# Two-layer transformer block with routed experts, compressed memory and slot attention

A Trainium2 kernel in Tile, and a series of changes to it. Each change is traced through the code, then its result is given.

Layer 0 normalises eight groups of 512 tokens, sends each token's row to two of eight experts by indirect scatter into `layer0.xsorted`, and runs the experts on 128-row tiles whose weights are picked by register offsets. Attention over 64 slots per batch follows, and layer 1 routes again, adding expert results into `sums` by accumulating scatter. PE, Activation and DVE run in code order under `tc.manual_schedule`, while generators such as `setup`, `compress`, `route_group` and `tile_table` are stepped by hand to interleave their instructions. One large tile, `big`, holds residuals, keys, values and scratch in turn. Tile derives all semaphores from the accesses it traces, except between the scatters, zero fills and fetches that the code declares disjoint.

## The inputs

The reference program's inputs, by name, type and shape:

~~~text
x: float32 [4, 1024, 256]
ctx_1024: float32 [4, 64, 256]
L0_xattn_conv_w: float32 [4, 256, 256]
L0_xattn_conv_b: float32 [256]
L0_ffn_routing_W: float32 [8, 256]
L0_ffn_expert_bias: float32 [8]
L0_ffn_sW1: float32 [256, 128]
L0_ffn_sb1: float32 [128]
L0_ffn_sW2: float32 [128, 256]
L0_ffn_sb2: float32 [256]
L0_ffn_rW1: float32 [8, 256, 128]
L0_ffn_rb1: float32 [8, 128]
L0_ffn_rW2: float32 [8, 128, 256]
L0_ffn_rb2: float32 [8, 256]
L1_xattn_Wq: float32 [256, 1024]
L1_xattn_bq: float32 [1024]
L1_xattn_Wk: float32 [256, 1024]
L1_xattn_bk: float32 [1024]
L1_xattn_Wv: float32 [256, 1024]
L1_xattn_bv: float32 [1024]
L1_xattn_Wo: float32 [1024, 256]
L1_xattn_bo: float32 [256]
L1_ffn_Wr: float32 [256, 8]
L1_ffn_W1: float32 [8, 256, 384]
L1_ffn_W2: float32 [8, 384, 256]
L1_ffn_W3: float32 [8, 256, 384]
~~~

## The kernel

This version passes the check below. Parts that the changes do not touch are left out, as marked.

~~~python
import math
from contextlib import ExitStack
import concourse.bass as bass
import concourse.tile as tile
from concourse import mybir
from concourse._compat import with_exitstack
from concourse.masks import make_identity
F32 = mybir.dt.float32
I32 = mybir.dt.int32
AF = mybir.ActivationFunctionType
ALU = mybir.AluOpType
AX = mybir.AxisListType
P = 128
B, T, D = 4, 1024, 256
NC = D // P
S = 64
GT = 4
GN = GT * P
E, GATE = 8, 32
CONV = 512
RATE = 4
COMP = S // RATE
HEADS, HD = 16, 64
HP = HEADS // 2
HK = HEADS * S
HID = 384
NH = HID // P
EPS = 1e-5
OFF_M, OFF_VO = 0, NC * HK
OFF_W3, OFF_W2, EXPERT = NC * HID, 2 * NC * HID, 2 * NC * HID + NH * D
HEAD, HALF = 5, GT * D
SLOT = max(OFF_VO + HP * D, 2 * EXPERT)
SLOTS = HEAD * HALF + (B - 1) * SLOT
TAIL = SLOTS + OFF_VO + HP * D
WHY = "worked out from counts, which cannot leave these bounds"
N = B * T
CAP = N + P
TILES = (2 * N + E * (P - 1)) // P
SPARE = TILES - 2 * N // P
EARLY0, SEEN0 = 48, 7
EARLY, SEEN = 24, 5
FINAL = TILES - EARLY
ROWS = E * CAP + SPARE * P
EXTRA = (0, 4)
# ... lines 45 to 74 left out
):
    nc = tc.nc
    const = ctx.enter_context(tc.tile_pool(name="const", bufs=1))
    bigpool = ctx.enter_context(tc.tile_pool(name="big", bufs=1))
    small = ctx.enter_context(tc.tile_pool(name="small", bufs=2))
    ps_mm = ctx.enter_context(tc.tile_pool(name="ps_mm", bufs=6, space=bass.MemoryType.PSUM))
    ps_o = ctx.enter_context(tc.tile_pool(name="ps_o", bufs=2, space=bass.MemoryType.PSUM))
    route = ctx.enter_context(tc.tile_pool(name="route", bufs=1))
    w0_stack = ctx.enter_context(ExitStack())
    wpool = w0_stack.enter_context(tc.tile_pool(name="w0", bufs=1))
    a_stack, tiles_stack = ExitStack(), ExitStack()
    xn0 = w0_stack.enter_context(tc.tile_pool(name="xn0", bufs=3))
    work0 = a_stack.enter_context(tc.tile_pool(name="work0", bufs=2))
    big = bigpool.tile([P, TAIL + (2 * B - HEAD) * HALF], F32, tag="big", name="big")
    def att(b, lo, n, parts=slice(None)):
        at = HEAD * HALF + b * SLOT + lo
        return big[parts, at : at + n]
    def spare(b, lo, n):
        return att(b, OFF_VO + lo, n)
    class Scratch:
        def __init__(self, b):
            self.b, self.at = b, 0
        def tile(self, shape, dtype, tag, name):
            dims = dict(zip("abc", shape[1:]))
            ap = spare(self.b, self.at, math.prod(dims.values()))[: shape[0]]
            self.at += math.prod(dims.values())
            return ap.rearrange(f"p ({' '.join(dims)}) -> p {' '.join(dims)}", **dims)
    def mm_tile(name):
        return ps_mm.tile([P, GN], F32, tag="mm", name=name)
    def o_tile(name):
        return ps_o.tile([P, D], F32, tag="o", name=name)
    def half_batch(g):
        at = g * HALF if g < HEAD else TAIL + (g - HEAD) * HALF
        return big[:, at : at + HALF].rearrange("p (j d) -> p j d", d=D)
    xres = [[half_batch(2 * b + h) for h in range(2)] for b in range(B)]
    rows = x.rearrange("b (h j p) d -> b h p j d", h=2, p=P)
    xs_tiles = {}
    def load_group(b, h):
        xs = work0.tile([P, GT, D], F32, tag="xs", name=f"xs_{b}_{h}", bufs=3)
        lo, end = (COMP, CONV) if h == 0 else (CONV + S, T)
        full = (GT - 1) * P
        nc.sync.dma_start(xs[:, : GT - 1, :], x[b, lo : lo + full, :].rearrange("(j p) d -> p j d", p=P))
        nc.sync.dma_start(xs[: end - lo - full, GT - 1, :], x[b, lo + full : end, :])
        if h == 1:
            nc.sync.dma_start(xs[P - S :, GT - 1, :], mem[b])
        nc.sync.dma_start(xres[b][h], rows[b, h])
        xs_tiles[b, h] = xs
    l0_order = [(b, 1) for b in range(B)] + [(b, 0) for b in range(B)]
    for k in range(3):
        load_group(*l0_order[k])
    w1_0 = wpool.tile([P, E, NC, P], F32, tag="w1_0", name="w1_0")
    w2_0 = wpool.tile([P, E, D], F32, tag="w2_0", name="w2_0")
    b2_0 = wpool.tile([P, E, D], F32, tag="b2_0", name="b2_0")
    sw1 = work0.tile([P, NC, P], F32, tag="sw1", name="sw1", bufs=1)
    sw2 = work0.tile([P, D], F32, tag="sw2", name="sw2", bufs=1)
    sb2_w = work0.tile([P, 2, D], F32, tag="sb2_w", name="sb2_w", bufs=1)
    b1_c = work0.tile([P, E + 1], F32, tag="b1_c", name="b1_c", bufs=1)
    sb1_c = b1_c[:, E:]
    rw_0 = work0.tile([P, NC, GATE], F32, tag="rw_0", name="rw_0", bufs=1)
    nc.vector.memset(rw_0, 0.0)
    eb_0 = work0.tile([P, E], F32, tag="eb_0", name="eb_0", bufs=1)
    nc.scalar.dma_start(rw_0[:, :, :E], routing_wT.rearrange("(c p) e -> p c e", p=P))
    nc.scalar.dma_start(eb_0, expert_bias.partition_broadcast(P))
    nc.scalar.dma_start(b1_c, b1T)
    nc.scalar.dma_start(sw1, sW1.rearrange("(c p) f -> p c f", p=P))
    nc.scalar.dma_start(sw2, sW2)
    nc.vector.memset(sb2_w, 0.0)
    for k in range(2):
        nc.scalar.dma_start(sb2_w[:1, k, :], sb2.unsqueeze(0))
    ident = const.tile([P, P], F32, tag="ident", name="ident")
    make_identity(nc, ident)
    neg_half = const.tile([P, 2 * GT], F32, tag="neg_half", name="neg_half")
    nc.gpsimd.memset(neg_half, -0.5)
    half_c = const.tile([P, 2 * B * GT * 2], F32, tag="half_c", name="half_c")
    nc.gpsimd.memset(half_c, 0.5)
    before = const.tile([P, E, E], F32, tag="before", name="before")
# ... lines 151 to 153 left out
    wr_1 = const.tile([P, NC, GATE], F32, tag="wr_1", name="wr_1")
    nc.vector.memset(wr_1, 0.0)
    nc.scalar.dma_start(wr_1[:, :, :E], Wr.rearrange("(c p) e -> p c e", p=P))
    bo_bc = const.tile([P, D], F32, tag="bo_bc", name="bo_bc")
    nc.scalar.dma_start(bo_bc, bo.partition_broadcast(P))
    ones = const.tile([P, P], F32, tag="ones", name="ones")
    nc.gpsimd.memset(ones, 1.0)
    tri = const.tile([P, P], F32, tag="tri", name="tri")
# ... lines 162 to 165 left out
    cap_c = const.tile([P, GT, E], F32, tag="cap_c", name="cap_c")
    for e in range(E):
        nc.gpsimd.memset(cap_c[:, :, e : e + 1], float(e * CAP))
    tile_i = const.tile([P, TILES], I32, tag="tile_i", name="tile_i")
    nc.gpsimd.iota(tile_i, [[1, TILES]], base=0, channel_multiplier=0)
    tile_n = const.tile([P, TILES], F32, tag="tile_n", name="tile_n")
    nc.gpsimd.tensor_copy(tile_n, tile_i)
    even_i = const.tile([P, N // P], I32, tag="even_i", name="even_i")
    nc.gpsimd.iota(even_i, [[2, N // P // 2], [0, 2]], base=2, channel_multiplier=0)
    even_n = const.tile([P, N // P], F32, tag="even_n", name="even_n")
    nc.gpsimd.tensor_copy(even_n, even_i)
    row_i = const.tile([P, 1], I32, tag="row_i", name="row_i")
    nc.gpsimd.iota(row_i, [[0, 1]], base=0, channel_multiplier=1)
    row_n = const.tile([P, 1], F32, tag="row_n", name="row_n")
    nc.gpsimd.tensor_copy(row_n, row_i)
    token_i = const.tile([P, 2 * B, GT], I32, tag="token_i", name="token_i")
    nc.gpsimd.iota(token_i.rearrange("p g j -> p (g j)"), [[P, 2 * B * GT]], base=0, channel_multiplier=1)
    token_n = const.tile([P, 2 * B, GT], F32, tag="token_n", name="token_n")
    nc.gpsimd.tensor_scalar(token_n, token_i, 1.0, None, ALU.add)
    pool_order, scatters = [], []
    def ln_begin(src, parts, name):
        stats = small.tile([P, GT, 6], F32, tag="stats", name=f"stats_{name}")
        mv = small.tile([P, GT, 2], F32, tag="mv", name=f"mv_{name}", bufs=4)
        ve = small.tile([P, GT], F32, tag="ve", name=f"ve_{name}", bufs=4)
        rstd = small.tile([P, GT], F32, tag="rstd", name=f"rstd_{name}", bufs=4)
# ... lines 191 to 199 left out
    def ln_end(dst, src, parts, name, state, on_act=False):
        mv, rstd = state
        n = len(parts)
        if on_act:
            shift = small.tile([P, GT], F32, tag="shift", name=f"shift_{name}", bufs=4)
# ... lines 205 to 210 left out
        for j, p in enumerate(parts):
            nc.vector.tensor_scalar(
                dst[:p, j, :], src[:p, j, :], mv[:p, j, 0:1], rstd[:p, j : j + 1], ALU.subtract, ALU.mult
            )
    def layernorm(dst, src, parts, name):
        ln_end(dst, src, parts, name, ln_begin(src, parts, name))
    def transposed(xn, name, pool, tag="xnT", bufs=None):
        xnT = pool.tile([P, NC, GN], F32, tag=tag, name=f"xnT_{name}", bufs=bufs)
        for c in range(NC):
            tr = mm_tile(f"tr_{name}_{c}")
            for j in range(GT):
                nc.tensor.transpose(tr[:, j * P : (j + 1) * P], xn[:, j, c * P : (c + 1) * P], ident)
            nc.scalar.copy(xnT[:, c, :], tr)
        return xnT
    def gate_products(xnT, w, name):
# ... lines 226 to 235 left out
        turned = small.tile([P, P], F32, tag="gl", name=f"glT_{name}", bufs=1)
        nc.scalar.copy(turned, ps)
        return turned
    def gate_logits(turned, name):
        ps = o_tile(f"lg_{name}")[:, :P]
        nc.tensor.transpose(ps, turned, ident)
        return ps.rearrange("p (j e) -> p j e", e=GATE)[:, :, :E]
    def top2(a, name, each, fine=False):
        gt = small.tile([P, GT, E, E], F32, tag="gt", name=f"gt_{name}", bufs=1)
        eq = small.tile([P, GT, E, E], F32, tag="eq", name=f"eq_{name}", bufs=1)
        sel = small.tile([P, GT, E], F32, tag="sel", name=f"sel_{name}")
# ... lines 247 to 259 left out
    def unordered(inst, group, other=None):
        tc.declare_no_dep(inst.ins, group=group, reason="disjoint rows")
        if other:
            tc.declare_no_dep(inst.ins, group=other, reason="disjoint rows")
        tc.add_to_no_dep_group(group, inst.ins)
    class Layer:
# ... lines 266 to 292 left out
        def zero_spare(self):
            for k in range(SPARE):
                self.zero_rows(E * CAP + k * P)
        def keep(self, shape, name, dtype=F32):
            return self.pool.tile(shape, dtype, tag=f"{name}{self.n}", name=f"{name}{self.n}")
        def zero_rows(self, at, pads=None):
            rows = self.xsorted[at : at + P, :] if isinstance(at, int) else self.xsorted[bass.ds(at, P), :]
            parts = [(rows, self.zero)]
            if pads is not None:
                parts = [(rows[:, :D], self.zero[:, :D]), (rows[:, D:], pads)]
            for dst, src in parts:
                unordered(nc.sync.dma_start(dst, src), f"scatter{self.n}", f"fetch{self.n}")
    def route_group(layer, g, lg, xn, name, fine=False):
        each = layer.choice[:, g]
        sel = yield from top2(lg, name, each, fine)
        yield
        cum = small.tile([P, GT, E], F32, tag="cum", name=f"cum_{name}")
        total = layer.keep([P, E], f"taken_{g}_")
        taken = layer.taken[-1]
        nc.vector.tensor_copy(cum[:, 0, :], taken)
        for j in range(GT):
            nc.vector.tensor_tensor(cum[:, j + 1, :] if j < GT - 1 else total, cum[:, j, :], sel[:, j, :], ALU.add)
        layer.taken.append(total)
        if fine:
            yield
        l2 = small.tile([P, GT, 2, E], F32, tag="l2", name=f"l2_{name}", bufs=1)
        nc.vector.tensor_tensor(l2, each, lg.unsqueeze(2).to_broadcast([P, GT, 2, E]), ALU.mult)
        nc.vector.tensor_reduce(layer.logit[:, g], l2, AX.X, ALU.add)
        if layer.n:
            yield
        ps = o_tile(f"rank_{name}")[:, : GT * E]
        nc.tensor.matmul(ps, tri, sel.rearrange("p j e -> p (j e)"), start=True, stop=False)
        nc.tensor.matmul(ps, ones, cum.rearrange("p j e -> p (j e)"), start=False, stop=True)
        yield
        place = small.tile([P, GT, E], F32, tag="place", name=f"place_{name}")
        nc.vector.tensor_tensor(place, ps.rearrange("p (j e) -> p j e", e=E), cap_c, ALU.add)
        mine = small.tile([P, GT, 2, E], F32, tag="mine", name=f"mine_{name}", bufs=1)
        nc.vector.tensor_tensor(mine, each, place.unsqueeze(2).to_broadcast([P, GT, 2, E]), ALU.mult)
        nc.vector.tensor_reduce(layer.row_of[:, g], mine, AX.X, ALU.add)
        slot = small.tile([P, GT, 2], I32, tag="slot", name=f"slot_{name}", bufs=3)
        nc.vector.tensor_copy(slot, layer.row_of[:, g])
        yield
        for j in range(GT):
            with tc.issue_after(pool_order[-1].ins):
                for k in range(2):
                    dma = nc.gpsimd.indirect_dma_start(
                        out=layer.xsorted,
                        out_offset=bass.IndirectOffsetOnAxis(ap=slot[:, j, k : k + 1], axis=0),
                        in_=xn[:, j, : D + layer.extra],
                        in_offset=None,
                    )
                    unordered(dma, f"scatter{layer.n}", f"fetch{layer.n}")
                    scatters.append(dma)
            yield
    def gather(layer, g, half, pool):
        ys = []
        for j in (2 * half, 2 * half + 1):
            for k in range(2):
                y = pool.tile([P, D], F32, tag="yk", name=f"yk{layer.n}_{g}{j}{k}", bufs=8)
                with tc.issue_after(pool_order[-1].ins):
                    nc.gpsimd.indirect_dma_start(
                        out=y,
# ... lines 355 to 360 left out
    def combine(layer, g, ys):
        xg = xres[g // 2][g % 2]
        for j, k, y in ys:
            nc.vector.scalar_tensor_tensor(
                xg[:, j, :], y, layer.weight[:, g, j, k : k + 1], xg[:, j, :], ALU.mult, ALU.add
            )
    layer0 = Layer(0, [e * NC * P for e in range(E)], route, spare(2, 6 * D, D + EXTRA[0]))
    def expert_weights():
        lastrow = spare(1, 0, E * P).rearrange("p (e f) -> p e f", e=E)
        nc.sync.dma_start(lastrow, rW1[:, D - 1, :].partition_broadcast(P))
        for c in range(NC):
            nc.sync.dma_start(w1_0[:, :, c, :], rW1[:, c * P : (c + 1) * P, :].rearrange("e p f -> p e f"))
        tr = o_tile("b1r")[:E, :P]
        nc.tensor.transpose(tr, b1_c[:, :E], ident)
        b1r = spare(1, E * P, P)[:E]
        nc.scalar.copy(b1r, tr)
        yield
        nc.sync.dma_start(w2_0, rW2.rearrange("e p d -> p e d"))
        nc.sync.dma_start(b2_0, rb2.partition_broadcast(P))
        with tc.issue_after(pool_order[-1].ins):
            for c in range(NC):
                nc.gpsimd.tensor_tensor(w1_0[:, :, c, :], w1_0[:, :, c, :], lastrow, ALU.subtract)
            nc.gpsimd.dma_start(w1_0[P - 1 :, :, NC - 1, :], b1r)
    def l0_stats(src, parts, name):
        stats = small.tile([P, GT, 6], F32, tag="stats", name=f"stats_{name}")
        mv = small.tile([P, GT, 2], F32, tag="mv", name=f"mv_{name}", bufs=4)
        if min(parts) < P:
            nc.vector.memset(mv, 0.0)
        for j, p in enumerate(parts):
            nc.vector.bn_stats(stats[:p, j, :], src[:p, j, :])
            nc.vector.bn_aggr(mv[:p, j, :], stats[:p, j, :])
        return mv
    def l0_powers(mvs, name):
        n = len(mvs)
        ve = small.tile([P, 2, GT], F32, tag="ve2", name=f"ve_{name}", bufs=3)
        rstd = small.tile([P, 2, GT], F32, tag="rstd2", name=f"rstd_{name}", bufs=3)
# ... lines 397 to 402 left out
    def memory_parts(i):
        return [P] * (GT - 1) + [P - COMP if l0_order[i][1] == 0 else P - S]
    def l0_gate(i, xn, xnT):
        turned = gate_products(xnT, rw_0, f"a{i}")
        ps = mm_tile(f"h_a{i}")
        for c in range(NC):
            nc.tensor.matmul(ps, sw1[:, c, :], xnT[:, c, :], start=(c == 0), stop=(c == NC - 1))
        sig = work0.tile([P, GN], F32, tag="sig", name=f"sig_a{i}")
        nc.scalar.activation(sig, ps, AF.Sigmoid, bias=sb1_c)
        ready[0, i] = (xn, gate_logits(turned, f"a{i}"), ps, sig)
    def l0_route(i):
        b, h = l0_order[i]
        xn, gl, ps, sig = ready.pop((0, i))
        lg = small.tile([P, GT, E], F32, tag="lg", name=f"lg_a{i}")
        nc.vector.tensor_tensor(lg, gl, eb_0.unsqueeze(1).to_broadcast([P, GT, E]), ALU.add)
        hT = work0.tile([P, GN], F32, tag="hT", name=f"hT_a{i}")
# ... lines 419 to 436 left out
    def l0_weights():
# ... lines 438 to 440 left out
        na, g, s, z, q = (small.tile([P, n], F32, tag=t, name=f"{t}_w", bufs=1) for t in ("na", "g", "s", "z", "q"))
# ... lines 442 to 454 left out
    def load_values(tab, i, n, top, engines):
        _, vals = nc.values_load_multi_w_load_instructions(
            tab[:, i : i + n], engines=engines, min_val=0, max_val=top, skip_runtime_bounds_check_because=WHY
        )
        return {i + k: v for k, v in enumerate(vals)}
    PE, DVE, SP = mybir.EngineType.PE, mybir.EngineType.DVE, mybir.EngineType.SP
    ACT = mybir.EngineType.Activation
    def l0_tiles(pool):
        first, offset = layer0.first, layer0.offset
        step = 8
        rows, offs = {}, {}
        w1 = w1_0.rearrange("p e c f -> p (e c f)")
        w2 = w2_0.rearrange("p e d -> p (e d)")
        b2 = b2_0.rearrange("p e d -> p (e d)")
        pairs = [range(i, min(i + 2, TILES)) for i in range(0, TILES, 2)]
        def load(tab, i, top, engines, values):
            if i % step == 0 and i < TILES:
                n = min(step, TILES - i)
                values.update(load_values(tab, i, n, top, engines))
        def fetch(q):
            i = pairs[q][0]
            load(first, i, ROWS - P, [SP], rows)
            load(offset, i, layer0.last_off, [DVE, ACT], offs)
            xt = pool.tile([P, 2, D], F32, tag="xt", name=f"xt0_{q}", bufs=5)
            for k, i in enumerate(pairs[q]):
                dma = nc.sync.dma_start(xt[:, k, :], layer0.xsorted[bass.ds(rows[i], P), :])
                if i < EARLY0:
                    tc.add_to_no_dep_group("fetch0", dma.ins)
            return xt
        def weights(q):
            w = pool.tile([P, 2, NC * P], F32, tag="w", name=f"w0_{q}", bufs=3)
            for k, i in enumerate(pairs[q]):
                src = w1[:, bass.ds(offs[i], NC * P)]
                if k:
                    nc.vector.tensor_copy(w[:, k, :], src)
                else:
                    nc.scalar.copy(w[:, k, :], src)
            return w
        def turn(q, xt):
            n = len(pairs[q])
            tr = mm_tile(f"xtr0_{q}")
            for k in range(n):
                for c in range(NC):
                    at = (k * NC + c) * P
                    nc.tensor.transpose(tr[:, at : at + P], xt[:, k, c * P : (c + 1) * P], ident)
            xT = pool.tile([P, 2, NC, P], F32, tag="xT", name=f"xT0_{q}", bufs=3)
            nc.scalar.copy(xT[:, :n].rearrange("p k c t -> p (k c t)"), tr[:, : n * D])
            return xT
        def up(q, xT, w):
            n = len(pairs[q])
            ps = mm_tile(f"h0_{q}")[:, : n * P]
            for k in range(n):
                for c in range(NC):
                    nc.tensor.matmul(
                        ps[:, k * P : (k + 1) * P],
                        w[:, k, c * P : (c + 1) * P],
# ... lines 511 to 513 left out
                    )
            sig = pool.tile([P, 2 * P], F32, tag="usig", name=f"usig0_{q}")
            uT = pool.tile([P, 2 * P], F32, tag="uT", name=f"uT0_{q}", bufs=3)
            nc.scalar.activation(sig[:, : n * P], ps, AF.Sigmoid)
            nc.vector.tensor_tensor(uT[:, : n * P], ps, sig[:, : n * P], ALU.mult)
            return uT
        def out_(q, uT):
            n = len(pairs[q])
            po = mm_tile(f"yo0_{q}")
            y = pool.tile([P, 2, D], F32, tag="y", name=f"y0_{q}", bufs=3)
            for k, i in enumerate(pairs[q]):
                nc.tensor.matmul(
                    po[:, k * D : (k + 1) * D],
                    uT[:, k * P : (k + 1) * P],
                    w2[:, bass.ds(at_pe[i], D)],
                    start=True,
                    stop=True,
                )
            for k, i in enumerate(pairs[q]):
                nc.vector.tensor_tensor(y[:, k, :], po[:, k * D : (k + 1) * D], b2[:, bass.ds(offs[i], D)], ALU.add)
            at = pairs[q][0] * P
            dst = layer0.ysorted[at : at + n * P, :].rearrange("(k p) d -> p k d", p=P)
            nc.sync.dma_start(dst, y[:, :n, :])
# ... lines 537 to 544 left out
        for q in range(last + 1):
# ... lines 546 to 553 left out
            if q > 0:
                load(offset, 2 * q, layer0.last_off, [PE], at_pe)
            if q + 2 < last:
                xTs[q + 2] = turn(q + 2, xts.pop(q + 2))
            if q >= ahead:
                yield
    def project(ctxT, w, bT, dst, name):
        for pr in range(HP):
            ps = mm_tile(f"{name}_{pr}")[:, :D]
            for c in range(NC):
                nc.tensor.matmul(
                    ps, w[:, c, pr * P : (pr + 1) * P], ctxT[:, c, :], start=(c == 0), stop=(c == NC - 1)
                )
            nc.scalar.activation(dst[:, pr, :], ps, AF.Identity, bias=bT[:, pr : pr + 1])
            yield
    def setup_keys(pool, ctxT, wk, wq, biases):
        kT = pool.tile([P, HP, B * S], F32, tag="kvT", name="kT")
        yield from project(ctxT, wk, biases[:, 1, :], kT, "k")
        last = pool.tile([P, HP, 1], F32, tag="last", name="last")
        nc.vector.tensor_copy(last, wq[:, :, D - 1 :])
        nc.vector.tensor_tensor(
            wq[:, :, : D - 1], wq[:, :, : D - 1], last.to_broadcast([P, HP, D - 1]), ALU.subtract
        )
        nc.vector.tensor_copy(wq[:, :, D - 1 :], biases[:, 0, :].unsqueeze(2))
        slots = big[:, HEAD * HALF : HEAD * HALF + B * SLOT].rearrange("p (b n) -> p b n", b=B)
        for pr in range(0, HP, 2):
            for part in range(NC):
                off = OFF_M + part * HK
                for hh in range(2):
                    at = slice(hh * HD, (hh + 1) * HD)
                    ps = mm_tile(f"m_{pr}_{part}_{hh}")
                    for g in range(2):
                        w = wq[at, pr + g, part * P : (part + 1) * P]
                        nc.tensor.matmul(
                            ps[:, g * B * S : (g + 1) * B * S], w, kT[at, pr + g, :], start=True, stop=True
                        )
                    src = ps.rearrange("p (g b s) -> p g b s", g=2, b=B)
                    heads = slots[:, :, off + pr * P : off + (pr + 2) * P]
                    dst = heads.rearrange("p b (g h s) -> p g h b s", g=2, h=2)[:, :, hh]
                    nc.scalar.mul(dst, src, HD**-0.5)
                yield
    def setup_values(pool, ctxT, wv, wo, biases):
        vT = pool.tile([P, HP, B * S], F32, tag="kvT", name="vT")
        yield from project(ctxT, wv, biases[:, 2, :], vT, "v")
        for b in (B - 1, 1, 0, 2):
            if b == 0:
                yield "v"
            for pr in range(0, HP, 2):
                for hh in range(2):
                    at = slice(hh * HD, (hh + 1) * HD)
                    ps = mm_tile(f"vo_{b}_{pr}_{hh}")
                    for g in range(2):
                        nc.tensor.matmul(
                            ps[at, g * D : (g + 1) * D],
                            vT[at, pr + g, b * S : (b + 1) * S],
                            wo[at, pr + g, :],
                            start=True,
                            stop=True,
                        )
                    dst = att(b, OFF_VO + pr * D, 2 * D, at)
                    if pr + hh == 0:
                        nc.vector.tensor_tensor(dst[:, :D], ps[at, :D], bo_bc[at, :], ALU.add)
                        nc.vector.tensor_copy(dst[:, D:], ps[at, D:])
                    else:
                        nc.scalar.copy(dst, ps[at, :])
                if b in (B - 1, 1):
                    yield
            if b not in (B - 1, 1):
                yield
    def at_prep(pool, b, h):
        name = f"b{b}{h}"
        xg = xres[b][h]
        xn = pool.tile([P, GT, D], F32, tag="xn", name=f"xn_{name}", bufs=1)
        state = ln_begin(xg, [P] * GT, name)
        yield
        ln_end(xn, xg, [P] * GT, name, state)
        nc.vector.memset(xn[:, :, D - 1 :], 1.0)
        yield
        ready[1, b, h] = transposed(xn, name, pool)
    def at_scores(pool, b, h, j, before):
        name = f"{b}{h}{j}"
        xnT = ready[1, b, h]
        L = pool.tile([P, HEADS, S], F32, tag="L", name=f"L_{name}", bufs=4)
        mx = small.tile([P, HEADS], F32, tag="mx", name=f"mx_{name}", bufs=4)
        sm = small.tile([P, HEADS], F32, tag="sm", name=f"sm_{name}", bufs=4)
# ... lines 639 to 664 left out
    def at_normalise(L, sm):
        nc.vector.reciprocal(sm, sm)
        nc.vector.tensor_tensor(L, L, sm.unsqueeze(2).to_broadcast([P, HEADS, S]), ALU.mult)
    def at_turn(pool, b, h, j, L):
        name = f"{b}{h}{j}"
        pT = pool.tile([P, HP, P], F32, tag="pT", name=f"pT_{name}")
# ... lines 671 to 692 left out
            def part(lo, k, f):
                at = places[n] + i * EXPERT + lo
                return big[:, at : at + k * f].rearrange("p (c f) -> p c f", f=f)
# ... lines 696 to 698 left out
    def l1_route(pool, b, h, fine):
# ... lines 700 to 702 left out
        xn = pool.tile([P, GT, D + layer1.extra], F32, tag="xnr", name=f"xnr_{name}")
        state = ln_begin(xg, [P] * GT, name)
        nc.sync.dma_start(sums[g * GN : (g + 1) * GN, :].rearrange("(j p) d -> p j d", p=P), xg)
        yield
        ln_end(xn[:, :, :D], xg, [P] * GT, name, state)
        yield
        xnT = transposed(xn, name, pool, "xnrT", 1)
        yield
        turned = gate_products(xnT, wr_1, name)
# ... lines 712 to 714 left out
        lg = small.tile([P, GT, E], F32, tag="lg", name=f"lg_{name}")
        nc.vector.tensor_copy(lg, gl)
        scatter = route_group(layer1, g, lg, xn, name, fine)
        for k in range(4 if fine else 2):
            next(scatter)
            if fine and k < 2:
                yield
        ex, lk = xn[:, :, D:], layer1.logit[:, g]
        w = small.tile([P, GT, 2], F32, tag="w", name=f"w_{name}")
        nc.vector.tensor_tensor(w[:, :, 1], lk[:, :, 1], lk[:, :, 0], ALU.subtract)
        yield
        nc.scalar.activation(w[:, :, 1], w[:, :, 1], AF.Exp)
        next(scatter)
        yield
        next(scatter)
        nc.vector.tensor_copy(ex[:, :, 0].bitcast(I32), token_i[:, g])
        nc.vector.tensor_copy(ex[:, :, 1], layer1.row_of[:, g, :, 0])
        nc.vector.tensor_scalar(w[:, :, 0], w[:, :, 1], 1.0, None, ALU.add)
        nc.vector.reciprocal(w[:, :, 0], w[:, :, 0])
        nc.vector.tensor_tensor(ex[:, :, 2], w[:, :, 1], w[:, :, 0], ALU.mult)
        nc.vector.tensor_tensor(ex[:, :, 3], w[:, :, 0], ex[:, :, 2], ALU.subtract)
        yield from scatter
    def tile_table(layer, pool, early=False):
# ... lines 738 to 741 left out
        count = pool.tile([P, E], F32, tag="count", name="count")
        nc.vector.tensor_copy(count, ps)
        layer.count = count
        if not (early or layer.n):
            behind_f = pool.tile([1, E], F32, tag="behind_f", name="behind_f")
# ... lines 747 to 761 left out
        for lo, n, full in sections:
            done = layer.done
            if done is not None:
                left = pool.tile([P, E], F32, tag="left", name="left")
# ... lines 766 to 768 left out
            tiles_of = pool.tile([P, E], F32, tag=f"tiles_of{full}", name="tiles_of")
            more = pool.tile([P, E, N // P], F32, tag="more", name="more")
# ... lines 771 to 784 left out
            begins = pool.tile([P, E], F32, tag=f"begins{full}", name="begins")
            upto = pool.tile([P, E, E], F32, tag="upto", name="upto")
# ... lines 787 to 790 left out
            skip = pool.tile([P, E], F32, tag=f"skip{full}", name="skip")
# ... lines 792 to 797 left out
            if full:
                room = pool.tile([P, E], F32, tag="room", name="room")
# ... lines 800 to 810 left out
        for lo, n, tiles_of, begins, skip, done in reversed(lookups):
            ends = pool.tile([parts, E], F32, tag="ends", name="ends")
            nc.vector.tensor_tensor(ends, begins[:parts], tiles_of[:parts], ALU.add)
            past = pool.tile([parts, n, E], F32, tag="past", name="past")
# ... lines 815 to 822 left out
            prod = pool.tile([parts, n, E], F32, tag="prod", name="prod")
            tab = pool.tile([parts, n], F32, tag="tab", name="tab")
# ... lines 825 to 835 left out
            off = pool.tile([1, n], F32, tag="off", name="off")
# ... lines 837 to 844 left out
        bound = pool.tile([P, E], F32, tag="bound", name="bound")
        delta = pool.tile([P, E], F32, tag="delta", name="delta")
# ... lines 847 to 851 left out
        moved = pool.tile([P, k, E], F32, tag="moved", name="moved")
        sums = []
        for i, v in enumerate((bound, delta, layer.shift)):
            at = pool.tile([P, k], F32, tag=f"at{i}", name="at")
            nc.vector.tensor_tensor(
                moved,
                layer.choice.rearrange("p g j k e -> p (g j k) e"),
                v.unsqueeze(1).to_broadcast([P, k, E]),
                ALU.mult,
            )
# ... lines 862 to 870 left out
    def rows_behind(pool):
        k = 2 * B * GT
        chosen = layer1.choice.rearrange("p g j k e -> p (g j) k e")
        taken = big[:, TAIL : TAIL + k * E].rearrange("p (n e) -> p n e", e=E)
        nc.vector.tensor_tensor(taken, chosen[:, :, 0, :], chosen[:, :, 1, :], ALU.add)
        yield
        number = token_n.rearrange("p g j -> p (g j)").unsqueeze(2).to_broadcast([P, k, E])
        nc.vector.scalar_tensor_tensor(taken, taken, 0.0, number, ALU.is_equal, ALU.mult)
        own = pool.tile([P, E], F32, tag="own", name="own")
        nc.vector.tensor_reduce(own, taken.rearrange("p n e -> p e n"), AX.X, ALU.max)
        yield
        ps = o_tile("own_ps")[:E, :P]
        nc.tensor.transpose(ps, own, ident)
        yield
        most = pool.tile([E, 1], F32, tag="most", name="most")
        nc.vector.tensor_reduce(most, ps, AX.X, ALU.max)
        diag = pool.tile([E, E], F32, tag="diag", name="diag")
        nc.vector.tensor_scalar(diag, ident[:E, :E], most, None, ALU.mult)
        behind_f = pool.tile([1, E], F32, tag="behind_f", name="behind_f")
        nc.vector.tensor_tensor(behind_f, layer1.count[:1], cap_c[:1, 0, :], ALU.add)
        nc.vector.tensor_copy(layer1.behind, behind_f)
        yield
        ps = o_tile("most_ps")[:, :E]
        nc.tensor.matmul(ps, ones[:E, :], diag, start=True, stop=True)
        yield
        other = pool.tile([P, E], F32, tag="other", name="other")
        nc.vector.scalar_tensor_tensor(other, own, 0.0, ps, ALU.is_equal, ALU.mult)
        nc.vector.tensor_tensor(own, own, other, ALU.add)
        nc.vector.tensor_scalar(own, own, -1.0, 0.0, ALU.add, ALU.max)
        pads = pool.tile([P, E, layer1.extra], F32, tag="pads", name="pads")
        nc.vector.tensor_copy(pads, layer1.pads.unsqueeze(1).to_broadcast([P, E, layer1.extra]))
        nc.vector.tensor_copy(pads[:, :, 0].bitcast(I32), own)
        for e, v in load_values(layer1.behind, 0, E, E * CAP - P, [SP]).items():
            layer1.zero_rows(v, pads[:, e, :])
    def l1_tiles(pool):
# ... lines 906 to 909 left out
        def fetch(i):
# ... lines 911 to 914 left out
            xt = pool.tile([P, D + layer1.extra], F32, tag="xt", name=f"xt_{i}", bufs=8)
# ... lines 916 to 919 left out
        def turn(i, xt):
            exs[i] = xt[:, D:]
            tr = mm_tile(f"xtr_{i}")[:, :D]
            for c in range(NC):
                nc.tensor.transpose(tr[:, c * P : (c + 1) * P], xt[:, c * P : (c + 1) * P], ident)
            xT = pool.tile([P, NC, P], F32, tag="xT", name=f"xT_{i}", bufs=3)
            nc.scalar.copy(xT.rearrange("p c t -> p (c t)"), tr)
            return xT
        def first_of(i):
            return i if EARLY <= i < FINAL else i - (i - (FINAL if i >= FINAL else 0)) % 2
        sets = sorted({first_of(i) for i in range(TILES)})
        def held(i):
            n = sets.index(first_of(i))
            return big[:, SLOTS + (OFF_M, OFF_VO)[n % 2] :][:, :OFF_W2]
        def copy_weights(i):
            if i < TILES and first_of(i) == i:
                third = nc.scalar.copy if i < EARLY else nc.vector.tensor_copy
                for copy, lo in ((nc.scalar.copy, 0), (third, OFF_W3)):
                    copy(held(i)[:, lo : lo + OFF_W3], weights[:, bass.ds(offs[i] + lo, OFF_W3)])
        def up(i, xT):
# ... lines 940 to 951 left out
            sig = pool.tile([P, HID], F32, tag="usig", name=f"usig_{i}", bufs=1)
            uT = pool.tile([P, NH, P], F32, tag="uT", name=f"uT_{i}", bufs=3)
# ... lines 954 to 958 left out
        def out_(i, uT):
            po = o_tile(f"yo_{i}")
            ex = exs.pop(i)
            token = small.tile([P, 1], I32, tag="token", name=f"token_{i}", bufs=8)
            nc.vector.tensor_copy(token, ex[:, :1].bitcast(I32))
            wt = small.tile([P, 2], F32, tag="wt", name=f"wt_{i}", bufs=3)
            nc.vector.scalar_tensor_tensor(
                wt[:, :1], ex[:, 1:2], layer1.pos[:, i : i + 1], ex[:, 3:4], ALU.is_equal, ALU.mult
            )
            nc.vector.tensor_tensor(wt[:, 1:], wt[:, :1], ex[:, 2:3], ALU.add)
            for k in range(NH):
                w = weights[:, bass.ds(offs[i] + OFF_W2 + k * D, D)]
                nc.tensor.matmul(po, uT[:, k, :], w, start=(k == 0), stop=(k == NH - 1))
            y = pool.tile([P, D], F32, tag="y", name=f"y_{i}", bufs=8)
            nc.vector.tensor_scalar(y, po, wt[:, 1:], None, ALU.mult)
            add = nc.gpsimd.indirect_dma_start(
                out=sums,
                out_offset=bass.IndirectOffsetOnAxis(ap=token, axis=0),
                in_=y,
                in_offset=None,
                compute_op=ALU.add,
            )
            pool_order.append(add)
            if not EARLY <= i < FINAL:
                pair = i // 2 if i < EARLY else (EARLY + i - FINAL) // 2
                tc.declare_no_dep(add.ins, group=f"pair{pair}", reason="disjoint rows")
                tc.add_to_no_dep_group(f"pair{pair}", add.ins)
# ... lines 986 to 1009 left out
    sp = setup_stack.enter_context(tc.tile_pool(name="setup", bufs=1, side="right"))
    def kv_weight(w, name):
        t = spare(B - 1, 0, NC * HK).rearrange("p (c f) -> p c f", c=NC)
        nc.sync.dma_start(t, w.rearrange("(c p) f -> p c f", p=P))
        return t
    def qo_weight(w, name):
        t = sp.tile([P, HP, D], F32, tag="wqo", name=name)
        nc.sync.dma_start(t, w.rearrange("(g p) d -> p g d", p=P))
        return t
    def setup():
        biases = sp.tile([P, 3, HP], F32, tag="biases", name="biases")
        for i, bT in enumerate((bqT, bkT, bvT)):
            nc.sync.dma_start(biases[:, i, :], bT)
        cn = sp.tile([P, 2, D], F32, tag="kvT", name="cn")
# ... lines 1024 to 1026 left out
        ctxT = sp.tile([P, NC, B * S], F32, tag="ctxT", name="ctxT")
        for c in range(NC):
            tr = o_tile(f"ctxt_{c}")
            for k in range(2):
                nc.tensor.transpose(tr[:, k * P : (k + 1) * P], cn[:, k, c * P : (c + 1) * P], ident)
            nc.scalar.copy(ctxT[:, c, :], tr)
        yield
        yield from setup_keys(sp, ctxT, wk, wq, biases)
        wv, wo = kv_weight(Wv, "wv"), qo_weight(Wo, "wo")
        yield
        yield from setup_values(sp, ctxT, wv, wo, biases)
    also, held = setup(), []
    old = spare(2, 0, 2 * D).rearrange("p (k d) -> p k d", k=2)
    for b in range(B):
        nc.gpsimd.dma_start(old[(b % 2) * S : (b % 2 + 1) * S, b // 2, :], x[b, CONV : CONV + S, :])
    cw = spare(0, 0, RATE * NC * D).rearrange("p (r c o) -> p r c o", r=RATE, c=NC)
    nc.gpsimd.dma_start(cw, conv_w.rearrange("r (c p) o -> p r c o", p=P))
    cb = spare(2, 5 * D, D)[: B * COMP]
    nc.gpsimd.dma_start(cb, conv_b.partition_broadcast(B * COMP))
    comp = spare(2, 4 * D, D)[: B * COMP]
    def compress():
        layernorm(old, old, [P] * 2, "old")
        yield
        oldT = spare(2, 2 * D, 2 * D).rearrange("p (c t) -> p c t", c=NC)
        for c in range(NC):
            tr = o_tile(f"oldt_{c}")
            for k in range(2):
                nc.tensor.transpose(tr[:, k * P : (k + 1) * P], old[:, k, c * P : (c + 1) * P], ident)
            nc.scalar.copy(oldT[:, c, :], tr)
        po = o_tile("comp_ps")
        steps = [(c, r) for c in range(NC) for r in range(RATE)]
        for c, r in steps:
            nc.tensor.matmul(
                po[: B * COMP, :],
                oldT[:, c, :].rearrange("p (i r) -> p i r", r=RATE)[:, :, r],
# ... lines 1062 to 1067 left out
    def step(gen):
        return next(gen, None)
    def fill(n):
        for _ in range(n):
            if not held:
                held.extend(k for k in [next(also)] if k)
    conv, experts = compress(), expert_weights()
    groups = len(l0_order)
    memories, xns, routes = {}, {}, {}
    with tc.manual_schedule(engines={getattr(mybir.EngineType, e) for e in ("PE", "Activation", "DVE")}):
        for k in range(-3, groups - 1):
            gate, norm, memory = k + 1, k + 2, k + 3
            if 0 <= gate < groups:
                xn = xns.pop(gate)
                xnT = transposed(xn, f"a{gate}", work0)
                nc.gpsimd.memset(xn[:, :, D - 1 :], 1.0)
            if k >= 0:
                for _ in range(3):
                    step(routes[k])
            if k == SEEN0 - 1:
                for _ in tile_table(layer0, Scratch(1), early=True):
                    pass
            if 0 <= norm < groups:
                xs = xs_tiles[l0_order[norm]]
                ln_end(xs, xs, memory_parts(norm), f"m{norm}", memories.pop(norm), on_act=True)
            mvs = []
            if memory < groups:
                mvs.append(l0_stats(xs_tiles[l0_order[memory]], memory_parts(memory), f"m{memory}"))
            if k == -2:
                step(conv)
            if 0 <= gate < groups:
                l0_gate(gate, xn, xnT)
            if k == -1:
                step(conv)
            fill(0 if k < -1 else 1 if k < 0 else 2)
            if 0 <= norm < groups:
# ... lines 1104 to 1128 left out
            if 0 <= norm < groups:
                xns[norm] = xn0.tile([P, GT, D], F32, tag="xn", name=f"xn_a{norm}")
# ... lines 1131 to 1143 left out
        lp = tiles_stack.enter_context(tc.tile_pool(name="tiles0", bufs=2))
# ... lines 1145 to 1161 left out
    route1 = ctx.enter_context(tc.tile_pool(name="route1", bufs=1))
# ... lines 1163 to 1168 left out
    tp = ctx.enter_context(tc.tile_pool(name="table", bufs=1, side="right"))
    lp = ctx.enter_context(tc.tile_pool(name="l1", bufs=2, side="right"))
    with tc.tile_pool(name="att", bufs=2) as ap:
# ... lines 1172 to 1184 left out
        def first_feed():
            b, h = order[0]
            xg = xres[b][h]
            xn = ap.tile([P, GT, D], F32, tag="xn", name="xn_first", bufs=1)
            xnT = ap.tile([P, NC, GN], F32, tag="xnT", name="xnT_first")
# ... lines 1190 to 1205 left out
        feeds = [feed(g) for g in range(groups)]
        routes = [l1_route(ap, b, h, (b, h) == order[-1]) for b, h in order]
        def go(gens, g, n=1):
            if 0 <= g < groups:
                for _ in range(n):
                    next(gens[g], None)
        def last_steps():
            table, behind = tile_table(layer1, tp), rows_behind(tp)
            go(routes, 7)
            yield
            go(routes, 6)
            for _ in range(7):
                go(routes, 7)
                yield
                go(routes, 6)
            go(routes, 7)
            next(table)
            for _ in range(6):
                yield
                go(routes, 7)
                next(table, None)
                next(behind, None)
            for gen in (table, behind):
                for _ in gen:
                    pass
        engines = {getattr(mybir.EngineType, e) for e in ("PE", "Activation", "DVE")}
        with tc.manual_schedule(engines=engines):
            first_feed()
            go(feeds, 1, 2)
            pending = []
            for t in range(len(tiles) + lag):
# ... lines 1237 to 1244 left out
                def normalise():
                    if pending:
                        at_normalise(*pending[-1][3:])
# ... lines 1248 to 1291 left out
def kernel(**inputs):
# ... lines 1293 to 1296 left out
    def columns(v):
        return v.reshape(-1, P).T
# ... lines 1299 to 1327 left out
    for name, v in laid.items():
        v = _np.ascontiguousarray(v)
        arrays[f"in_{name}_dram"] = v
        args.append(
            nc.dram_tensor(f"in_{name}_dram", v.shape, mybir.dt.from_np(v.dtype), kind="ExternalInput").ap()
        )
    args.append(nc.dram_tensor("out_0_dram", (B, T, D), F32, kind="ExternalOutput").ap())
# ... lines 1335 to 1339 left out
~~~

## The check

Each version is built for the chip and then run in the instruction-level simulator with its race detector on. The run must end, and the outputs must be finite and agree with the reference within bounds. A version can fail by a data race (a PSUM bank conflict among them), a semaphore race, a deadlock, NaN or inf, wrong values, a read of memory that it has not written, or a refusal by the build. The simulator fills memory that was never written with NaN and refuses most reads of bytes that still belong to an earlier tile. Tile gives a tile its slot at its first write; tiles of one tag take their slots in the order in which the code first writes them, while other ready work may be reordered; a deadlock over slots is found when the kernel is built.

## Change 1, to the kernel above

~~~diff
--- before.py
+++ after.py
@@ -29,6 +29,7 @@
 OFF_M, OFF_VO = 0, NC * HK
 OFF_W3, OFF_W2, EXPERT = NC * HID, 2 * NC * HID, 2 * NC * HID + NH * D
 HEAD, HALF = 5, GT * D
+W0 = NC * P + 8
 SLOT = max(OFF_VO + HP * D, 2 * EXPERT)
 SLOTS = HEAD * HALF + (B - 1) * SLOT
 TAIL = SLOTS + OFF_VO + HP * D
@@ -122,9 +123,9 @@
     l0_order = [(b, 1) for b in range(B)] + [(b, 0) for b in range(B)]
     for k in range(3):
         load_group(*l0_order[k])
-    w1_0 = wpool.tile([P, E, NC, P], F32, tag="w1_0", name="w1_0")
-    w2_0 = wpool.tile([P, E, D], F32, tag="w2_0", name="w2_0")
-    b2_0 = wpool.tile([P, E, D], F32, tag="b2_0", name="b2_0")
+    w1_0 = wpool.tile([P, E, W0], F32, tag="w1_0", name="w1_0")
+    w2_0 = wpool.tile([P, E, W0], F32, tag="w2_0", name="w2_0")
+    b2_0 = wpool.tile([P, E, W0], F32, tag="b2_0", name="b2_0")
     sw1 = work0.tile([P, NC, P], F32, tag="sw1", name="sw1", bufs=1)
     sw2 = work0.tile([P, D], F32, tag="sw2", name="sw2", bufs=1)
     sb2_w = work0.tile([P, 2, D], F32, tag="sb2_w", name="sb2_w", bufs=1)
@@ -364,23 +365,15 @@
             nc.vector.scalar_tensor_tensor(
                 xg[:, j, :], y, layer.weight[:, g, j, k : k + 1], xg[:, j, :], ALU.mult, ALU.add
             )
-    layer0 = Layer(0, [e * NC * P for e in range(E)], route, spare(2, 6 * D, D + EXTRA[0]))
+    layer0 = Layer(0, [e * W0 for e in range(E)], route, spare(2, 6 * D, D + EXTRA[0]))
     def expert_weights():
-        lastrow = spare(1, 0, E * P).rearrange("p (e f) -> p e f", e=E)
-        nc.sync.dma_start(lastrow, rW1[:, D - 1, :].partition_broadcast(P))
         for c in range(NC):
-            nc.sync.dma_start(w1_0[:, :, c, :], rW1[:, c * P : (c + 1) * P, :].rearrange("e p f -> p e f"))
-        tr = o_tile("b1r")[:E, :P]
-        nc.tensor.transpose(tr, b1_c[:, :E], ident)
-        b1r = spare(1, E * P, P)[:E]
-        nc.scalar.copy(b1r, tr)
-        yield
-        nc.sync.dma_start(w2_0, rW2.rearrange("e p d -> p e d"))
-        nc.sync.dma_start(b2_0, rb2.partition_broadcast(P))
-        with tc.issue_after(pool_order[-1].ins):
-            for c in range(NC):
-                nc.gpsimd.tensor_tensor(w1_0[:, :, c, :], w1_0[:, :, c, :], lastrow, ALU.subtract)
-            nc.gpsimd.dma_start(w1_0[P - 1 :, :, NC - 1, :], b1r)
+            dst = w1_0[:, :, c * P : (c + 1) * P]
+            nc.sync.dma_start(dst, rW1[:, c * P : (c + 1) * P, :].rearrange("e p f -> p e f"))
+        nc.scalar.copy(w1_0[:, :, NC * P : NC * P + 1], b1_c[:, :E].unsqueeze(2))
+        yield
+        nc.sync.dma_start(w2_0[:, :, :D], rW2.rearrange("e p d -> p e d"))
+        nc.sync.dma_start(b2_0[:, :, :D], rb2.partition_broadcast(P))
     def l0_stats(src, parts, name):
         stats = small.tile([P, GT, 6], F32, tag="stats", name=f"stats_{name}")
         mv = small.tile([P, GT, 2], F32, tag="mv", name=f"mv_{name}", bufs=4)
@@ -463,7 +456,7 @@
         first, offset = layer0.first, layer0.offset
         step = 8
         rows, offs = {}, {}
-        w1 = w1_0.rearrange("p e c f -> p (e c f)")
+        w1 = w1_0.rearrange("p e f -> p (e f)")
         w2 = w2_0.rearrange("p e d -> p (e d)")
         b2 = b2_0.rearrange("p e d -> p (e d)")
         pairs = [range(i, min(i + 2, TILES)) for i in range(0, TILES, 2)]
@@ -569,12 +562,12 @@
     def setup_keys(pool, ctxT, wk, wq, biases):
         kT = pool.tile([P, HP, B * S], F32, tag="kvT", name="kT")
         yield from project(ctxT, wk, biases[:, 1, :], kT, "k")
-        last = pool.tile([P, HP, 1], F32, tag="last", name="last")
-        nc.vector.tensor_copy(last, wq[:, :, D - 1 :])
-        nc.vector.tensor_tensor(
-            wq[:, :, : D - 1], wq[:, :, : D - 1], last.to_broadcast([P, HP, D - 1]), ALU.subtract
-        )
-        nc.vector.tensor_copy(wq[:, :, D - 1 :], biases[:, 0, :].unsqueeze(2))
+        for pr in range(HP):
+            last = wq[:, pr, D - 1 :]
+            nc.scalar.activation(wq[:, pr, : D - 1], wq[:, pr, : D - 1], AF.Identity, bias=last, scale=-1.0)
+            if pr == HP // 2 - 1:
+                yield
+        nc.scalar.mul(wq[:, :, D - 1 :], biases[:, 0, :].unsqueeze(2), -1.0)
         slots = big[:, HEAD * HALF : HEAD * HALF + B * SLOT].rearrange("p (b n) -> p b n", b=B)
         for pr in range(0, HP, 2):
             for part in range(NC):
@@ -590,7 +583,7 @@
                     src = ps.rearrange("p (g b s) -> p g b s", g=2, b=B)
                     heads = slots[:, :, off + pr * P : off + (pr + 2) * P]
                     dst = heads.rearrange("p b (g h s) -> p g h b s", g=2, h=2)[:, :, hh]
-                    nc.scalar.mul(dst, src, HD**-0.5)
+                    nc.scalar.mul(dst, src, -(HD**-0.5))
                 yield
     def setup_values(pool, ctxT, wv, wo, biases):
         vT = pool.tile([P, HP, B * S], F32, tag="kvT", name="vT")
@@ -1040,7 +1033,7 @@
     for b in range(B):
         nc.gpsimd.dma_start(old[(b % 2) * S : (b % 2 + 1) * S, b // 2, :], x[b, CONV : CONV + S, :])
     cw = spare(0, 0, RATE * NC * D).rearrange("p (r c o) -> p r c o", r=RATE, c=NC)
-    nc.gpsimd.dma_start(cw, conv_w.rearrange("r (c p) o -> p r c o", p=P))
+    nc.sync.dma_start(cw, conv_w.rearrange("r (c p) o -> p r c o", p=P))
     cb = spare(2, 5 * D, D)[: B * COMP]
     nc.gpsimd.dma_start(cb, conv_b.partition_broadcast(B * COMP))
     comp = spare(2, 4 * D, D)[: B * COMP]
@@ -1080,7 +1073,6 @@
             if 0 <= gate < groups:
                 xn = xns.pop(gate)
                 xnT = transposed(xn, f"a{gate}", work0)
-                nc.gpsimd.memset(xn[:, :, D - 1 :], 1.0)
             if k >= 0:
                 for _ in range(3):
                     step(routes[k])
@@ -1093,11 +1085,11 @@
             mvs = []
             if memory < groups:
                 mvs.append(l0_stats(xs_tiles[l0_order[memory]], memory_parts(memory), f"m{memory}"))
-            if k == -2:
+            if k == -1:
                 step(conv)
             if 0 <= gate < groups:
                 l0_gate(gate, xn, xnT)
-            if k == -1:
+            if k == 0:
                 step(conv)
             fill(0 if k < -1 else 1 if k < 0 else 2)
             if 0 <= norm < groups:
~~~

The change stores layer 0's expert bias in an extra column of `w1_0`, drops the last-row subtraction and the memset of ones, negates `wq` in `setup_keys`, and moves the `cw` load and the `compress` steps. Two things are to be checked: whether `up` in `l0_tiles` still adds each expert's bias before the sigmoid and the product, and whether the negations in `setup_keys` cancel.

`nc.scalar.copy(w1_0[:, :, NC * P : NC * P + 1], ...)` puts each expert's bias in column 256 of its 264-column block. `weights` copies `w1[:, bass.ds(offs[i], NC * P)]`, which is columns 0 to 255 from offset `e * W0`: it stops one column short of the bias. `up` multiplies the two 128-column pieces of that copy, then runs `nc.scalar.activation(sig[:, : n * P], ps, AF.Sigmoid)` with no bias and multiplies `ps` by `sig`.

The bias used to enter through row `D - 1` of `w1_0`, filled from `b1r` and met by the column of ones. The diff removes both. So `uT` holds the gated value of x·W where x·W + b is meant, for every routed row.

In `setup_keys` the activation gives `last` − `wq`, the negative of the old difference, and the bias column is multiplied by −1.0 after the activations that read `last`. The copy out of PSUM scales by `-(HD**-0.5)`, so the signs cancel. The keys are right; the layer 0 expert outputs, and all that follows from them, are finite and wrong.

Verdict: it gives wrong values.

Result: the version gave wrong values.

~~~text
output 0 (4, 1024, 256): relative error 8.036e-02 (under 2e-2 is asked for); farthest at (0, 2, 119): 3.126499652862549 for 3.7643113136291504
~~~

## Change 2, to the kernel above

This one passes the check and is taken as given; a later change starts from it.

~~~diff
--- before.py
+++ after.py
@@ -1093,11 +1093,11 @@
             mvs = []
             if memory < groups:
                 mvs.append(l0_stats(xs_tiles[l0_order[memory]], memory_parts(memory), f"m{memory}"))
-            if k == -2:
+            if k == -1:
                 step(conv)
             if 0 <= gate < groups:
                 l0_gate(gate, xn, xnT)
-            if k == -1:
+            if k == 0:
                 step(conv)
             fill(0 if k < -1 else 1 if k < 0 else 2)
             if 0 <= norm < groups:
~~~

## Change 3, to the kernel above

~~~diff
--- before.py
+++ after.py
@@ -1080,7 +1080,6 @@
             if 0 <= gate < groups:
                 xn = xns.pop(gate)
                 xnT = transposed(xn, f"a{gate}", work0)
-                nc.gpsimd.memset(xn[:, :, D - 1 :], 1.0)
             if k >= 0:
                 for _ in range(3):
                     step(routes[k])
~~~

The change removes the gpsimd memset that sets the last column of `xn` to 1.0 after `transposed` in the layer 0 loop. Two things are to be checked: whether column `D - 1` of the rows scattered to `layer0.xsorted` holds what the last row of `w1_0` is to be multiplied by, and whether the scatters of `xn` remain ordered after its last write.

`expert_weights` subtracts `lastrow` from both chunks of `w1_0`, then `nc.gpsimd.dma_start(w1_0[P - 1 :, :, NC - 1, :], b1r)` replaces partition 127 of chunk 1. That is input row 255, and it now holds the expert's bias b. `route_group` scatters `xn[:, j, : D + layer.extra]`; `EXTRA[0]` is 0, so columns 0 to 255 go to `layer0.xsorted`. `fetch` brings the rows back, `turn` transposes them and `up` multiplies them by these weights.

With the memset, element 255 of each row is 1.0 and the product adds 1.0·b. Without it, element 255 is the row's own normalised feature x255, and the product adds x255·b. Each pre-activation is off by (x255 − 1)·b before the sigmoid. The memset stood after `transposed(xn, ...)`, so gating and the shared expert never saw the ones, and layer 0's routing is unaffected.

The scatters read `xn` and Tile orders them behind its last remaining write, the normalisation, so no race arises. The routed experts' outputs are finite but carry the wrong bias term, which `combine` adds into the residual.

Verdict: it gives wrong values.

Result: the version gave wrong values.

~~~text
output 0 (4, 1024, 256): relative error 1.066e-01 (under 2e-2 is asked for); farthest at (1, 921, 229): 2.2471861839294434 for 0.5091103911399841
~~~

## Change 4, on top of change 2

~~~diff
--- before.py
+++ after.py
@@ -29,6 +29,7 @@
 OFF_M, OFF_VO = 0, NC * HK
 OFF_W3, OFF_W2, EXPERT = NC * HID, 2 * NC * HID, 2 * NC * HID + NH * D
 HEAD, HALF = 5, GT * D
+W0 = NC * P + 8
 SLOT = max(OFF_VO + HP * D, 2 * EXPERT)
 SLOTS = HEAD * HALF + (B - 1) * SLOT
 TAIL = SLOTS + OFF_VO + HP * D
@@ -122,9 +123,9 @@
     l0_order = [(b, 1) for b in range(B)] + [(b, 0) for b in range(B)]
     for k in range(3):
         load_group(*l0_order[k])
-    w1_0 = wpool.tile([P, E, NC, P], F32, tag="w1_0", name="w1_0")
-    w2_0 = wpool.tile([P, E, D], F32, tag="w2_0", name="w2_0")
-    b2_0 = wpool.tile([P, E, D], F32, tag="b2_0", name="b2_0")
+    w1_0 = wpool.tile([P, E, W0], F32, tag="w1_0", name="w1_0")
+    w2_0 = wpool.tile([P, E, W0], F32, tag="w2_0", name="w2_0")
+    b2_0 = wpool.tile([P, E, W0], F32, tag="b2_0", name="b2_0")
     sw1 = work0.tile([P, NC, P], F32, tag="sw1", name="sw1", bufs=1)
     sw2 = work0.tile([P, D], F32, tag="sw2", name="sw2", bufs=1)
     sb2_w = work0.tile([P, 2, D], F32, tag="sb2_w", name="sb2_w", bufs=1)
@@ -364,23 +365,15 @@
             nc.vector.scalar_tensor_tensor(
                 xg[:, j, :], y, layer.weight[:, g, j, k : k + 1], xg[:, j, :], ALU.mult, ALU.add
             )
-    layer0 = Layer(0, [e * NC * P for e in range(E)], route, spare(2, 6 * D, D + EXTRA[0]))
+    layer0 = Layer(0, [e * W0 for e in range(E)], route, spare(2, 6 * D, D + EXTRA[0]))
     def expert_weights():
-        lastrow = spare(1, 0, E * P).rearrange("p (e f) -> p e f", e=E)
-        nc.sync.dma_start(lastrow, rW1[:, D - 1, :].partition_broadcast(P))
         for c in range(NC):
-            nc.sync.dma_start(w1_0[:, :, c, :], rW1[:, c * P : (c + 1) * P, :].rearrange("e p f -> p e f"))
-        tr = o_tile("b1r")[:E, :P]
-        nc.tensor.transpose(tr, b1_c[:, :E], ident)
-        b1r = spare(1, E * P, P)[:E]
-        nc.scalar.copy(b1r, tr)
-        yield
-        nc.sync.dma_start(w2_0, rW2.rearrange("e p d -> p e d"))
-        nc.sync.dma_start(b2_0, rb2.partition_broadcast(P))
-        with tc.issue_after(pool_order[-1].ins):
-            for c in range(NC):
-                nc.gpsimd.tensor_tensor(w1_0[:, :, c, :], w1_0[:, :, c, :], lastrow, ALU.subtract)
-            nc.gpsimd.dma_start(w1_0[P - 1 :, :, NC - 1, :], b1r)
+            dst = w1_0[:, :, c * P : (c + 1) * P]
+            nc.sync.dma_start(dst, rW1[:, c * P : (c + 1) * P, :].rearrange("e p f -> p e f"))
+        nc.scalar.copy(w1_0[:, :, NC * P : NC * P + 1], b1_c[:, :E].unsqueeze(2))
+        yield
+        nc.sync.dma_start(w2_0[:, :, :D], rW2.rearrange("e p d -> p e d"))
+        nc.sync.dma_start(b2_0[:, :, :D], rb2.partition_broadcast(P))
     def l0_stats(src, parts, name):
         stats = small.tile([P, GT, 6], F32, tag="stats", name=f"stats_{name}")
         mv = small.tile([P, GT, 2], F32, tag="mv", name=f"mv_{name}", bufs=4)
@@ -463,7 +456,7 @@
         first, offset = layer0.first, layer0.offset
         step = 8
         rows, offs = {}, {}
-        w1 = w1_0.rearrange("p e c f -> p (e c f)")
+        w1 = w1_0.rearrange("p e f -> p (e f)")
         w2 = w2_0.rearrange("p e d -> p (e d)")
         b2 = b2_0.rearrange("p e d -> p (e d)")
         pairs = [range(i, min(i + 2, TILES)) for i in range(0, TILES, 2)]
@@ -482,9 +475,9 @@
                     tc.add_to_no_dep_group("fetch0", dma.ins)
             return xt
         def weights(q):
-            w = pool.tile([P, 2, NC * P], F32, tag="w", name=f"w0_{q}", bufs=3)
+            w = pool.tile([P, 2, NC * P + 1], F32, tag="w", name=f"w0_{q}", bufs=3)
             for k, i in enumerate(pairs[q]):
-                src = w1[:, bass.ds(offs[i], NC * P)]
+                src = w1[:, bass.ds(offs[i], NC * P + 1)]
                 if k:
                     nc.vector.tensor_copy(w[:, k, :], src)
                 else:
@@ -514,8 +507,10 @@
                     )
             sig = pool.tile([P, 2 * P], F32, tag="usig", name=f"usig0_{q}")
             uT = pool.tile([P, 2 * P], F32, tag="uT", name=f"uT0_{q}", bufs=3)
-            nc.scalar.activation(sig[:, : n * P], ps, AF.Sigmoid)
-            nc.vector.tensor_tensor(uT[:, : n * P], ps, sig[:, : n * P], ALU.mult)
+            for k in range(n):
+                at, bias = slice(k * P, (k + 1) * P), w[:, k, NC * P :]
+                nc.scalar.activation(sig[:, at], ps[:, at], AF.Sigmoid, bias=bias)
+                nc.vector.scalar_tensor_tensor(uT[:, at], ps[:, at], bias, sig[:, at], ALU.add, ALU.mult)
             return uT
         def out_(q, uT):
             n = len(pairs[q])
@@ -569,12 +564,12 @@
     def setup_keys(pool, ctxT, wk, wq, biases):
         kT = pool.tile([P, HP, B * S], F32, tag="kvT", name="kT")
         yield from project(ctxT, wk, biases[:, 1, :], kT, "k")
-        last = pool.tile([P, HP, 1], F32, tag="last", name="last")
-        nc.vector.tensor_copy(last, wq[:, :, D - 1 :])
-        nc.vector.tensor_tensor(
-            wq[:, :, : D - 1], wq[:, :, : D - 1], last.to_broadcast([P, HP, D - 1]), ALU.subtract
-        )
-        nc.vector.tensor_copy(wq[:, :, D - 1 :], biases[:, 0, :].unsqueeze(2))
+        for pr in range(HP):
+            last = wq[:, pr, D - 1 :]
+            nc.scalar.activation(wq[:, pr, : D - 1], wq[:, pr, : D - 1], AF.Identity, bias=last, scale=-1.0)
+            if pr == HP // 2 - 1:
+                yield
+        nc.scalar.mul(wq[:, :, D - 1 :], biases[:, 0, :].unsqueeze(2), -1.0)
         slots = big[:, HEAD * HALF : HEAD * HALF + B * SLOT].rearrange("p (b n) -> p b n", b=B)
         for pr in range(0, HP, 2):
             for part in range(NC):
@@ -590,7 +585,7 @@
                     src = ps.rearrange("p (g b s) -> p g b s", g=2, b=B)
                     heads = slots[:, :, off + pr * P : off + (pr + 2) * P]
                     dst = heads.rearrange("p b (g h s) -> p g h b s", g=2, h=2)[:, :, hh]
-                    nc.scalar.mul(dst, src, HD**-0.5)
+                    nc.scalar.mul(dst, src, -(HD**-0.5))
                 yield
     def setup_values(pool, ctxT, wv, wo, biases):
         vT = pool.tile([P, HP, B * S], F32, tag="kvT", name="vT")
@@ -1040,7 +1035,7 @@
     for b in range(B):
         nc.gpsimd.dma_start(old[(b % 2) * S : (b % 2 + 1) * S, b // 2, :], x[b, CONV : CONV + S, :])
     cw = spare(0, 0, RATE * NC * D).rearrange("p (r c o) -> p r c o", r=RATE, c=NC)
-    nc.gpsimd.dma_start(cw, conv_w.rearrange("r (c p) o -> p r c o", p=P))
+    nc.sync.dma_start(cw, conv_w.rearrange("r (c p) o -> p r c o", p=P))
     cb = spare(2, 5 * D, D)[: B * COMP]
     nc.gpsimd.dma_start(cb, conv_b.partition_broadcast(B * COMP))
     comp = spare(2, 4 * D, D)[: B * COMP]
@@ -1080,7 +1075,6 @@
             if 0 <= gate < groups:
                 xn = xns.pop(gate)
                 xnT = transposed(xn, f"a{gate}", work0)
-                nc.gpsimd.memset(xn[:, :, D - 1 :], 1.0)
             if k >= 0:
                 for _ in range(3):
                     step(routes[k])
~~~

The change carries layer 0's expert bias in an extra column of `w1_0`, applies it in `up`, drops the last-row subtraction and the ones memset, negates `wq` in `setup_keys`, and loads `cw` from sync. Two things are to be checked: whether `w[:, k, NC * P :]` holds the bias of each tile's expert, and whether `setup_keys`, with its extra yield, still gives correctly signed keys in time.

The copy in `expert_weights` puts column e of `b1_c` into column 256 of expert e's 264-column block, and the offsets are `e * W0`. `weights` now copies 257 columns on either engine, the last ending at 7·264 + 256 = 2104 of 2112, so `w[:, k, NC * P :]` is that tile's bias. The weights are the stationary operand, so the rows of `ps` are hidden units and the bias runs down the partitions with them. Sigmoid takes `ps` plus bias, and the DVE forms (`ps` + bias)·`sig`. Element 255 of a row again meets the true row 255.

In `setup_keys` the activations give `last` − `wq`. Column `D - 1` is overwritten with −1.0 times the bias after they have read it, and `-(HD**-0.5)` restores the sign. The new yield lies between the two halves of this work, ahead of the matmuls that read `wq`. `fill` is held up only by the `"v"` of `setup_values`, which lies behind all of `setup_keys`, so the keys of every batch are traced before the values of batches 0 and 2.

Verdict: it passes the check.

Result: the version passed the check.
